# A change to a kernel

A Trainium2 kernel in raw Bass. Each change is traced through the code before it is run; then its result is given, and at the end why.

## The inputs

From the reference program:

~~~python
kernel_name = 'mk_metaformer_d1_conv_nchw512_r4_369be5'
_drawn_inputs = setup_inputs
def setup_inputs(seed: int=0):
    np.random.seed(seed)
    _w = jnp.asarray
    def _rec_inputs():
        import jax
        import jax.numpy as jnp
        _gk = jax.random.key(seed)
        x = -0.000125 + 0.9999 * jax.random.normal(jax.random.fold_in(_gk, 1), (16, 128, 16, 16), jnp.float32)
        return x
    x = _rec_inputs()
    def _L0_conv_setup():
        import jax, jax.numpy as jnp
        import numpy as np
        EPS = 1e-08
        def _compute_W(V, C, eps=EPS):
            W = jnp.eye(C, dtype=V.dtype)
            def step(W, v):
                v = v / (jnp.linalg.norm(v) + eps)
                W = W - 2.0 * jnp.outer(v, v @ W)
                return (W, None)
            W, _ = jax.lax.scan(step, W, V)
            return W
        key = jax.random.key(seed)
        k1, k2 = jax.random.split(key)
        x = jax.random.normal(k1, (16, 128, 16, 16), dtype=jnp.float32)
        V = jax.random.normal(k2, (32, 128), dtype=jnp.float32)
        return {'x': x, 'V': V}
    _L0_conv_all = _L0_conv_setup()
    _L0_conv_in = {k: v for k, v in _L0_conv_all.items() if k in ('V',)}
    del _L0_conv_all
    def _L0_ffn_setup():
        import jax, jax.numpy as jnp
        import numpy as np
        NUM_EXPERTS = 32
        GROUP_SIZE = 4
        NUM_GROUPS = NUM_EXPERTS // GROUP_SIZE
        C_CAP = 1.0
        key = jax.random.key(seed)
        ks = jax.random.split(key, 5)
        B, S, H = (16, 512, 128)
        D_FF = int(H * 4 * (2.0 / 3.0))
        x = jax.random.normal(ks[0], (B, S, H), dtype=jnp.float32)
        W_router = jax.random.normal(ks[1], (H, NUM_EXPERTS), dtype=jnp.float32) * (1.0 / np.sqrt(H))
        b_router = jnp.zeros((NUM_EXPERTS,), dtype=jnp.float32)
        W_up = jax.random.normal(ks[2], (NUM_GROUPS, H, D_FF), dtype=jnp.float32) * (1.0 / np.sqrt(H))
        b_up = jnp.zeros((NUM_GROUPS, D_FF), dtype=jnp.float32)
        W_down = jax.random.normal(ks[3], (NUM_EXPERTS, D_FF, H), dtype=jnp.float32) * (1.0 / np.sqrt(D_FF))
        b_down = jnp.zeros((NUM_EXPERTS, H), dtype=jnp.float32)
        return {'x': x, 'W_router': W_router, 'b_router': b_router, 'W_up': W_up, 'b_up': b_up, 'W_down': W_down, 'b_down': b_down}
    _L0_ffn_all = _L0_ffn_setup()
    _L0_ffn_in = {k: v for k, v in _L0_ffn_all.items() if k in ('W_router', 'b_router', 'W_up', 'b_up', 'W_down', 'b_down')}
    del _L0_ffn_all
    return {'x': x, 'L0_conv_V': _L0_conv_in['V'], 'L0_ffn_W_router': _L0_ffn_in['W_router'], 'L0_ffn_b_router': _L0_ffn_in['b_router'], 'L0_ffn_W_up': _L0_ffn_in['W_up'], 'L0_ffn_b_up': _L0_ffn_in['b_up'], 'L0_ffn_W_down': _L0_ffn_in['W_down'], 'L0_ffn_b_down': _L0_ffn_in['b_down']}
def setup_inputs(seed=0):
    import zlib
    import numpy as np
    out = dict(_drawn_inputs(seed))
    spreads = {'L0_ffn_b_router': (0.0, 0.8), 'L0_ffn_b_up': (0.0, 0.8), 'L0_ffn_b_down': (0.0, 0.765)}
    factors = {}
    for name, (base, spread) in spreads.items():
        noise = np.random.default_rng([zlib.crc32(name.encode()), seed]).standard_normal(out[name].shape)
        drawn = base * np.exp(spread * noise) if base else spread * noise
        out[name] = jnp.asarray(drawn.astype(out[name].dtype))
    for name, factor in factors.items():
        out[name] = (out[name] * factor).astype(out[name].dtype)
    return out
~~~

## The kernel

This version passes the check below. Parts that the changes do not touch are left out, as marked.

~~~python
import numpy as np
from contextlib import ExitStack
import concourse.bass as bass
from concourse import mybir
IMAGES, C, SIDE = 16, 128, 16
PIX = SIDE * SIDE
TOK = IMAGES * PIX
E = 32
K = TOK // E
GROUPS = 8
PER = E // GROUPS
DFF = 341
HH = 32
P = 128
CH = TOK // 512
TPC = 4
TILES = TOK // P
ROW = C + E
FF = [(0, 128), (128, 128), (256, DFF - 256)]
FR = DFF - 256
LEVELS = HH.bit_length() - 1
FLOOR = 2.0 ** -102
FULL_EXP_ROUNDS, FULL_MAN_ROUNDS = 7, 23
QUARTERS = P // E
BLOCKS = 4
CANDS = 8 * QUARTERS * BLOCKS
DEPTH = 32
LIFT = 33 / 32
C32 = {}
_at = 0
for _n, _w in [("ident", P), ("centre", P), ("two_eye", HH), ("merge", LEVELS * HH), ("merge0", HH), ("tile_start", 1), ("slot_col", 1)]:
    C32[_n] = (_at, _at + _w)
    _at += _w
C32_COLS = _at
# ... lines 35 to 41 left out
XAHEAD = 4
XSLOTS = (3, 2, 2, 2, 1, 1, 1, 1, 1)
ACT_STATS = (2, 3, 4, 5, 6)
DVE_STATS = tuple(g for g in range(CH) if g not in ACT_STATS)
LATE_STATS = 4
SCALE_LAG = 3
KEYS_LAG = 6
FIRST_FINDS = 8
ON_PE = 6
SCATTERED = E - ON_PE
HOTS = 3
INTO = tuple((SCATTERED - 1 - e) % 2 for e in range(SCATTERED))
AHEAD = E
UNIT_SIZES = (2, 2, 4, 4, 4, 4, 4, 4, 4)
UNITS = tuple((sum(UNIT_SIZES[:k]), n) for k, n in enumerate(UNIT_SIZES))
UNIT_OF = tuple(k for k, n in enumerate(UNIT_SIZES) for _ in range(n))
def finds_before_up(k, j):
    downed = UNITS[k - 1][0] if k else 0
    return min(E, FIRST_FINDS + downed + 3 * k + j + 1)
def finds_before_down(e):
    ups = 3 * min(UNIT_OF[e] + 2, len(UNITS))
    return min(E, FIRST_FINDS + e + ups + 1)
# ... lines 64 to 92 left out
def metaformer_block(nc, x, V, w_router, b_router, w_up, b_up, w_down, b_down, c32, c16, ch16, ccol, out):
    f32, f16, bf16, i32 = mybir.dt.float32, mybir.dt.float16, mybir.dt.bfloat16, mybir.dt.int32
    ALU, ACT, AX = mybir.AluOpType, mybir.ActivationFunctionType, mybir.AxisListType
    rows = nc.dram_tensor("token_rows", (TOK, ROW), f32, kind="Internal").ap()
    acc = [nc.dram_tensor(f"acc{i}", (TOK, C), f32, kind="Internal").ap() for i in range(2)]
    ctx = ExitStack()
    with ctx:
        def sb(name, shape, dt=f32):
            return ctx.enter_context(nc.sbuf_tensor(name, shape, dt))
        def pb(name, shape, dt=f32):
            return ctx.enter_context(nc.psum_tensor(name, shape, dt))
        def sem(name):
            return ctx.enter_context(nc.semaphore(name))
        k32 = sb("k32", [P, C32_COLS])
        k16 = sb("k16", [P, C16_COLS], f16)
        kh16 = sb("kh16", [P, CH16_COLS], f16)
        def c_(name, n=P):
            return k32[0:n, slice(*C32[name])]
        ident, centre = c_("ident"), c_("centre")
# ... lines 112 to 119 left out
        X = sb("X", [P, CH, 512])
# ... lines 121 to 123 left out
        v_t = sb("v_t", [P, HH])
# ... lines 125 to 132 left out
        cb = sb("cb", [P, C + E])
        warm = sb("warm", [1, 2])
        router = sb("router", [P, E])
        router_b = sb("router_b", [P, E])
        stage_w = sb("stage_w", [P, C + 2 * E])
# ... lines 138 to 145 left out
        mv2 = sb("mv2", [P, CH, TPC, 2])
        ve2 = sb("ve2", [P, CH, TPC])
        rs2 = sb("rs2", [P, CH, TPC])
        mhalf = sb("mhalf", [P, TPC])
        shift2 = sb("shift2", [P, CH, TPC])
        x1 = sb("x1", [P, TILES, C])
        xf = sb("xf", [P, TILES, C])
# ... lines 153 to 155 left out
        S = sb("S", [P, TILES, E])
# ... lines 157 to 192 left out
        after = sb("after", [P, GROUPS, P], f16)
# ... lines 194 to 210 left out
        pr = act[:, 1, :, :].rearrange("p j n -> p (j n)")[:, 0:CH * P].rearrange("p (g u e) -> p g u e", g=CH, u=TPC)
        y0, y1, ysum, yo = x1, xf, x1, X
        columns = wide16[:, :, :].rearrange("p i n -> p (i n)")
        def hot(k):
            w = wdn[:, (k % HOTS) * 8:(k % HOTS + 1) * 8, :, :]
            return w.rearrange("p e j c -> p (e j c)").bitcast(bf16)
        rest = key[:, :, :].rearrange("p g n -> p (g n)")[:, 0:ON_PE * C].rearrange("p (k c) -> p k c", k=ON_PE)
        S16 = S[:, :, :].rearrange("p t e -> p (t e)").bitcast(bf16)
        parts = [S16[:, 0:ON_PE * C], S16[:, CH * P:CH * P + ON_PE * C], zero[:, :].bitcast(bf16)[:, 0:ON_PE * C]]
        parts = [t.rearrange("p (k c) -> p k c", k=ON_PE) for t in parts]
        PZ = pb("PZ", [P, 4, 512])
        PT = pb("PT", [P, 2, 512])
        PM = pb("PM", [P, 2, 512])
        s_const = sem("constants_loaded")
        s_const16 = sem("counting_constants_loaded")
        s_v = sem("v_loaded")
        s_router = sem("router_loaded")
        s_x = [sem(f"x_loaded{g}") for g in range(CH)]
        s_wup = sem("w_up_loaded")
        s_wdn = sem("w_down_loaded")
        s_bup = sem("b_up_loaded")
        s_zero = sem("zero_ready")
        s_set = sem("w_setup_pe")
        s_setv = sem("w_setup_dve")
        s_vc = sem("v_products_ready")
        s_seta = sem("w_setup_act")
        s_fill = sem("fills_ready")
        s_wst = sem("stage_w_ready")
        s_wones = sem("warm_one_ready")
        s_top8 = sem("top8_ready")
        s_top8t = sem("top8_transposed")
        s_top8ts = sem("top8_transposed_in_sbuf")
# ... lines 243 to 265 left out
        dch = sem("dve_chain")
        ach = sem("act_chain")
        pch = sem("pool_chain")
        s_xt = sem("x_transposed")
        s_xts = sem("x_transposed_in_sbuf")
        s_z = sem("mixed_ready")
        s_st1 = sem("channel_stats_ready")
        s_rs1 = sem("channel_rstd_ready")
        s_x1 = sem("residual_ready")
        s_st2 = sem("token_stats_ready")
        s_sta = sem("channel_square_sums_ready")
        s_xf = sem("normalised_ready")
        s_zfree = sem("mixed_used")
        s_lg = sem("logits_ready")
        s_exp = sem("exp_ready")
        s_S = sem("softmax_ready")
        s_sT = sem("softmax_transposed")
        s_key = sem("keys_ready")
        s_rows_x = sem("rows_x_stored")
        s_rows_s = sem("rows_s_stored")
        s_acc0 = sem("acc0_filled")
        s_acc1 = sem("acc1_filled")
        s_sum = sem("count_sums_ready")
        s_tie = sem("tie_totals_ready")
        s_tieb = sem("tie_bases_ready")
# ... lines 291 to 298 left out
        s_idx = sem("indices_ready")
        s_g = [sem(f"gathered{k}") for k in range(len(UNITS))]
        s_gT = sem("gathered_transposed")
        s_gTs = sem("gathered_transposed_in_sbuf")
# ... lines 303 to 320 left out
        acc_v = [a.rearrange("(p g u) c -> g p u c", g=CH, u=TPC) for a in acc]
        def out_bank(g):
            return (PZ[:, 0, :], PZ[:, 1, :], PT[:, 0, :], PT[:, 1, :], PM[:, 0, :], PM[:, 1, :], PZ[:, 2, :], PZ[:, 3, :])[g]
        def down_bank(e):
            return (PZ[:, 2, 0:C], PZ[:, 3, 0:C], PM[:, 1, 0:C])[e % 3]
        def b4(t):
            return t.unsqueeze(2).to_broadcast([P, TPC, E])
        def per_chunk(t, g):
            return t[:, g * TPC:(g + 1) * TPC, :]
        @block.sync
        def _(sp):
            sp.dma_start(v_raw[:, :], V).then_inc(s_v, 16)
            sp.dma_start(k32[:, :], c32).then_inc(s_const, 16)
            for g in range(CH):
                sp.dma_start(X[:, g, :].rearrange("p (u n) -> p u n", u=TPC), x_v[g // 2, g % 2]).then_inc(s_x[g], 16)
            sp.dma_start(k16[:, :], c16).then_inc(s_const16, 16)
            sp.dma_start(kh16[:, :], ch16).then_inc(s_const16, 16)
            sp.dma_start(wup[:, :, :], w_up.rearrange("g c f -> c g f")).then_inc(s_wup, 16)
            for j, (f0, fn) in enumerate(FF):
                sp.dma_start(bup[0:fn, j, :], b_up[f0:f0 + fn, :]).then_inc(s_bup, 16)
            for j in range(2):
                sp.dma_start(wdn[:, :, j, :], w_down[:, j * P:(j + 1) * P, :].rearrange("e f c -> f e c")).then_inc(s_wdn, 16)
            sp.dma_start(wdn2[0:FR, :, :], w_down[:, 2 * P:DFF, :].rearrange("e f c -> f e c")).then_inc(s_wdn, 16)
            sp.dma_start(wdn2[FR:FR + 1, :, :], b_down.rearrange("(o e) c -> o e c", o=1)).then_inc(s_wdn, 16)
            sp.wait_ge(s_zero, 1)
            for q in range(4):
                sp.dma_start(acc[1][q * 1024:(q + 1) * 1024, :].rearrange("(p k) c -> p (k c)", p=P), zero[:, :]).then_inc(s_acc1, 16)
            for g in range(CH + 2):
                if g < CH:
                    sp.wait_ge(s_x1, TPC * (g + 1))
                    sp.dma_start(acc_v[0][g], per_chunk(x1, g)).then_inc(s_acc0, 16)
                if g >= 2:
                    sp.wait_ge(s_S, g - 1)
                    sp.dma_start(rows_v[g - 2, :, :, C:ROW], per_chunk(S, g - 2)).then_inc(s_rows_s, 16)
            for g in range(CH):
                sp.wait_ge(s_xf, g + 1)
                sp.dma_start(rows_v[g, :, :, 0:C], per_chunk(xf, g)).then_inc(s_rows_x, 16)
            sp.wait_ge(s_idx, 1)
            sp.dma_start(columns, ccol.to_broadcast([P, TOK])).then_inc(s_col, 16)
            sp.wait_ge(s_sc[0], 16 * INTO.count(0))
            for g in range(CH):
                sp.dma_start(per_chunk(y0, g), acc_v[0][g]).then_inc(s_y[g], 16)
            for g in range(CH):
                sp.wait_ge(s_yo, g + 1)
                sp.dma_start(out_v[g // 2, g % 2], yo[:, g, :].rearrange("p (u n) -> p u n", u=TPC)).then_inc(s_out, 16)
            sp.wait_ge(s_out, 16 * CH)
        @block.gpsimd
        def _(pool):
            nch = [0]
            def link(ins):
                nch[0] += 1
                ins.then_inc(pch, 1)
                pool.wait_ge(pch, nch[0])
            link(nc.gpsimd.memset(mhalf[:, :], -0.5))
            nc.gpsimd.memset(zero[:, :], 0.0).then_inc(s_zero, 1)
            pool.wait_ge(s_const16, 32)
            nc.gpsimd.tensor_scalar(same_guess[:, :], same_expert, LIFT / (QUARTERS * BLOCKS), None, ALU.mult).then_inc(s_same, 1)
            def channel_rstd(g):
                if g in ACT_STATS:
                    pool.wait_ge(s_sta, ACT_STATS.index(g) + 1)
                    link(nc.gpsimd.tensor_scalar(ve1[:, g, :], sq_sum1[:, g, :], 1.0 / C, 1e-6, ALU.mult, ALU.add))
                else:
                    pool.wait_ge(s_st1, TPC * (DVE_STATS.index(g) + 1))
                    link(nc.gpsimd.tensor_scalar(ve1[:, g, :], mv1[:, g, :, 1], 1e-6, None, ALU.add))
                nc.gpsimd.tensor_tensor(rs1[:, g, :], ve1[:, g, :], mhalf[:, :], ALU.pow).then_inc(s_rs1, 1)
            for g in range(XAHEAD):
                channel_rstd(g)
            for g in range(CH + SCALE_LAG):
                if g < CH:
                    pool.wait_ge(s_st2, g + 1)
                    link(nc.gpsimd.tensor_tensor(rs2[:, g, :], ve2[:, g, :], mhalf[:, :], ALU.pow))
                    pool.wait_ge(s_zfree, g + 1)
                    L = lg[:, g, :, :]
                    link(nc.gpsimd.tensor_tensor(L, L, b4(rs2[:, g, :]), ALU.mult))
                    if g == 0:
                        pool.wait_ge(s_router, 32)
                    nc.gpsimd.tensor_tensor(L, L, router_b[:, :].unsqueeze(1).to_broadcast([P, TPC, E]), ALU.subtract).then_inc(s_bias, 1)
                if 2 <= g < 2 + CH - XAHEAD:
                    channel_rstd(XAHEAD - 2 + g)
                if g >= SCALE_LAG:
                    h = g - SCALE_LAG
                    pool.wait_ge(s_smr, h + 1)
                    nc.gpsimd.tensor_tensor(per_chunk(S, h), pr[:, h, :, :], b4(rsm[:, h, :]), ALU.mult).then_inc(s_S, 1)
            pool.wait_ge(s_S, CH)
            nc.gpsimd.memset(act[64:P, :, 2, :], 1.0).then_inc(s_fill, 1)
            def gather(e):
                pool.wait_ge(s_idx, e + 1)
                nc.gpsimd.indirect_dma_start(
                    out=xg[:, e, :], out_offset=None, in_=rows[:, :],
                    in_offset=bass.IndirectOffsetOnAxis(ap=idx[:, e:e + 1], axis=0)).then_inc(s_g[UNIT_OF[e]], 16)
            def scatter(e):
                pool.wait_ge(s_eo, e + 1)
                i = INTO[e]
                if e >= 2:
                    pool.wait_ge(s_sc[i], 16 * INTO[:e].count(i))
                nc.gpsimd.indirect_dma_start(
                    out=acc[i][:, :], out_offset=bass.IndirectOffsetOnAxis(ap=idx[:, e:e + 1], axis=0),
                    in_=eo[:, e, :], in_offset=None, compute_op=ALU.add).then_inc(s_sc[i], 16)
            pool.wait_ge(s_rows_x, 16 * CH)
            pool.wait_ge(s_rows_s, 16 * CH)
            pool.wait_ge(s_acc0, 16 * CH)
            pool.wait_ge(s_acc1, 16 * 4)
            for e in range(AHEAD):
                gather(e)
# ... lines 425 to 429 left out
                e += 1
            while e < SCATTERED:
                scatter(e)
                e += 1
        @block.scalar
        def _(a):
            nch = [0]
            def link(ins):
                nch[0] += 1
                ins.then_inc(ach, 1)
                a.wait_ge(ach, nch[0])
            a.dma_start(router[:, :], w_router).then_inc(s_router, 16)
            a.dma_start(router_b[:, :], b_router.rearrange("(o e) -> o e", o=1).to_broadcast([P, E])).then_inc(s_router, 16)
            a.wait_ge(s_wones, 1)
            nc.scalar.activation(warm[:, 1:2], warm[:, 0:1], ACT.Sqrt)
            a.wait_ge(s_vsq, 1)
            nc.scalar.activation(v_norm[:, 1:2], v_norm[:, 0:1], ACT.Sqrt).then_inc(s_seta, 1)
            def copy_x(g):
                a.wait_ge(s_xt, g + 1)
                if g in ACT_STATS:
                    for u in range(TPC):
                        ins = nc.scalar.activation(xT[:, g, u, :], PT[:, g % 2, u * P:(u + 1) * P], ACT.Copy,
                                                   accum_out=sum1[:, g, u:u + 1])
                    ins.then_inc(s_xts, 1)
                    a.wait_ge(s_xts, g + 1)
                    link(nc.scalar.activation(neg_mean1[:, g, :], sum1[:, g, :], ACT.Copy, scale=-1.0 / C))
                    for u in range(TPC):
                        ins = nc.scalar.activation(xf[:, g * TPC + u, :], xT[:, g, u, :], ACT.Square, bias=neg_mean1[:, g, u:u + 1],
                                                   accum_out=sq_sum1[:, g, u:u + 1])
                    ins.then_inc(s_sta, 1)
                else:
                    nc.scalar.activation(xT[:, g, :, :], PT[:, g % 2, :].rearrange("p (u c) -> p u c", u=TPC), ACT.Copy).then_inc(s_xts, 1)
            def exps(g):
                a.wait_ge(s_lg, g + 1)
                for u in range(TPC):
                    ins = nc.scalar.activation(pr[:, g, u, :], lg[:, g, u, :], ACT.Exp, bias=mn[:, g, u:u + 1], scale=-1.0,
                                               accum_out=sm[:, g, u:u + 1])
                ins.then_inc(s_exp, 1)
            for g in range(XAHEAD):
                copy_x(g)
            def keys(g):
                a.wait_ge(s_sT, g + 1)
                nc.scalar.activation(key[:, g, :], PM[:, g % 2, 0:P], ACT.Copy, bias=FLOOR).then_inc(s_key, 1)
# ... lines 473 to 485 left out
            while done < CH:
                keys(done)
                done += 1
            def normalise(g):
                for u in range(TPC):
                    t = g * TPC + u
                    ins = nc.scalar.activation(xf[:, t, :], x1[:, t, :], ACT.Identity, bias=shift2[:, g, u:u + 1], scale=rs2[:, g, u:u + 1])
                ins.then_inc(s_xf, 1)
            a.wait_ge(s_shift, 1)
            normalise(0)
            a.wait_ge(s_high, 1)
            with nc.allow_low_precision(reason="a sum of at most CH * P signs is exact in float16"):
                nc.scalar.activation(junk_a[:, :], keys2, ACT.Sign, bias=high[:, 0:1], scale=-1.0, accum_out=cnt_a[:, 0:1]).then_inc(s_cnta, 1)
            for g in range(1, CH - 1):
                normalise(g)
            a.wait_ge(s_selp, 2)
            nc.scalar.activation(selT[:, 1, :], PT[:, 1, :], ACT.Copy).then_inc(s_selp2, 1)
            normalise(CH - 1)
            a.wait_ge(s_base, 2)
            for g in range(GROUPS // 2, GROUPS):
                nc.scalar.activation(cum[:, g, 0:P], PZ[:, 1, (g - GROUPS // 2) * P:(g - GROUPS // 2 + 1) * P], ACT.Identity,
                                     bias=base[:, g:g + 1]).then_inc(s_cuma, 1)
            nc.scalar.activation(warm[:, 1:2], warm[:, 0:1], ACT.Silu)
            for k, (e0, n) in enumerate(UNITS):
                a.wait_ge(s_gT, k + 1)
                if k >= 2:
                    a.wait_ge(s_up, 3 * (k - 1))
                nc.scalar.activation(xgT[:, k % 2, 0:n * P], PT[:, 0, 0:n * P], ACT.Copy).then_inc(s_gTs, 1)
                if k == 0:
                    a.wait_ge(s_bup, 48)
                    a.wait_ge(s_fill, 1)
                for j, (f0, fn) in enumerate(FF):
                    a.wait_ge(s_up, 3 * k + j + 1)
                    if k >= 2 and j == 0:
                        a.wait_ge(s_dn, UNITS[k - 1][0])
                    src = PT[0:fn, 1, 0:n * P] if (3 * k + j) % 2 == 0 else PM[0:fn, 0, 0:n * P]
                    nc.scalar.activation(act[0:fn, k % 2, j, 0:n * P], src, ACT.Silu, bias=bup[0:fn, j, e0 // PER:e0 // PER + 1]).then_inc(s_act, 1)
            a.wait_ge(s_rows_x, 16 * CH)
            a.wait_ge(s_sc[1], 16 * INTO.count(1))
            for g in range(CH):
                a.dma_start(per_chunk(y1, g), acc_v[1][g]).then_inc(s_y[g], 16)
            for g in range(CH):
                a.wait_ge(s_yT, g + 1)
                nc.scalar.activation(yo[:, g, :], out_bank(g), ACT.Copy).then_inc(s_yo, 1)
        @block.vector
        def _(v):
            nch = [0]
            def link(ins):
                nch[0] += 1
                ins.then_inc(dch, 1)
                v.wait_ge(dch, nch[0])
            tiles, waiting = [0], []
            def join_stats1():
                if waiting:
                    g, u, at = waiting.pop()
                    v.wait_ge(dch, at)
                    nc.vector.bn_aggr(mv1[:, g, u, :], bn1[:, g, u, :]).then_inc(s_st1, 1)
            def stats1(n=1):
                for _ in range(n):
                    join_stats1()
                    g, u = DVE_STATS[tiles[0] // TPC], tiles[0] % TPC
                    if u == 0:
                        v.wait_ge(s_xts, g + 1)
                    nc.vector.bn_stats(bn1[:, g, u, :], xT[:, g, u, :]).then_inc(dch, 1)
                    nch[0] += 1
                    waiting.append((g, u, nch[0]))
                    tiles[0] += 1
            nc.vector.memset(warm[:, 0:1], 1.0).then_inc(s_wones, 1)
            v.wait_ge(s_v, 16)
            nc.vector.scalar_tensor_tensor(v_sq[:, :], v_raw[:, :], 1.0, v_raw[:, :], ALU.mult, ALU.mult, accum_out=v_norm[:, 0:1]).then_inc(s_vsq, 1)
            v.wait_ge(s_const, 16)
            nc.vector.tensor_copy(cb[:, 0:C], centre)
            v.wait_ge(s_set, 1)
            nc.vector.tensor_scalar(cb[:, C:C + E], PM[:, 1, 0:E], -1.0, None, ALU.mult)
            nc.vector.tensor_scalar(stage_w[:, C + E:C + 2 * E], PM[:, 1, 0:E], -1.0, None, ALU.mult).then_inc(s_setv, 1)
            v.wait_ge(s_seta, 1)
            link(nc.vector.tensor_scalar(v_norm[:, 1:2], v_norm[:, 1:2], 1e-8, None, ALU.add))
            link(nc.vector.reciprocal(v_norm[:, 2:3], v_norm[:, 1:2]))
            nc.vector.tensor_scalar(v_vb[:, 0:C], v_raw[:, :], v_norm[:, 2:3], None, ALU.mult).then_inc(s_setv, 1)
            v.wait_ge(s_set, 2)
            nc.vector.tensor_copy(v_t[:, :], PM[:, 0, 0:HH]).then_inc(s_setv, 1)
            v.wait_ge(s_set, 3)
            nc.vector.tensor_tensor(gm[:, :, :], PM[0:HH, 1, 0:HH].unsqueeze(1).to_broadcast([HH, LEVELS, HH]),
                                    c_("merge", HH).rearrange("p (l h) -> p l h", l=LEVELS), ALU.mult)
            link(nc.vector.tensor_tensor(g0[:, :], PM[0:HH, 1, 0:HH], c_("merge0", HH), ALU.mult))
            nc.vector.scalar_tensor_tensor(Tt[:, :], gm[:, 0, :], -4.0, c_("two_eye", HH), ALU.mult, ALU.add)
            nc.vector.scalar_tensor_tensor(Tm[:, :], g0[:, :], -4.0, c_("two_eye", HH), ALU.mult, ALU.add).then_inc(s_setv, 1)
            v.wait_ge(s_set, 4)
            nc.vector.tensor_copy(v_c[:, :], PZ[0:HH, 0, 0:C])
            nc.vector.tensor_copy(v_vb[:, C:C + E], PZ[0:HH, 0, C:C + E]).then_inc(s_vc, 1)
            for l in range(1, LEVELS):
                if l > 2:
                    stats1()
                v.wait_ge(s_set, 3 + 2 * l)
                nc.vector.tensor_copy(Am[:, :], PM[0:HH, 0, 0:HH]).then_inc(s_setv, 1)
                if l > 1:
                    stats1()
                v.wait_ge(s_set, 4 + 2 * l)
                nc.vector.tensor_tensor(Tm[:, :], Tm[:, :], PM[0:HH, 1, 0:HH], ALU.subtract)
                nc.vector.tensor_tensor(Tt[:, :], Tt[:, :], PM[0:HH, 1, HH:2 * HH], ALU.subtract).then_inc(s_setv, 1)
            n = 2 + 2 * LEVELS
            stats1(1)
            v.wait_ge(s_set, n + 1)
            nc.vector.tensor_copy(t_vb[:, :], PM[0:HH, 0, 0:C + E]).then_inc(s_setv, 1)
            stats1(2)
            join_stats1()
            v.wait_ge(s_set, n + 2)
            nc.vector.tensor_tensor(stage_w[:, 0:C + E], cb[:, :], PM[:, 1, 0:C + E], ALU.subtract).then_inc(s_wst, 1)
            def zview(g, lo, n):
                return PZ[:, 2 * (g % 2):2 * (g % 2) + 2, 0:2 * (C + 2 * E)].rearrange("p k (w c) -> p k w c", w=2)[:, :, :, lo:lo + n]
            def residual(g):
                v.wait_ge(s_rs1, g + 1)
                for u in range(TPC):
                    if u % 2 == 0:
                        v.wait_ge(s_z, 2 * g + u // 2 + 1)
                    z = PZ[:, 2 * (g % 2) + u // 2, (u % 2) * (C + 2 * E):(u % 2) * (C + 2 * E) + C]
                    nc.vector.scalar_tensor_tensor(x1[:, g * TPC + u, :], z, rs1[:, g, u:u + 1], xT[:, g, u, :],
                                                   ALU.mult, ALU.add).then_inc(s_x1, 1)
            def stats2(g):
                v.wait_ge(s_x1, TPC * (g + 1))
                for u in range(TPC):
                    ins = nc.vector.bn_stats(bn2[:, g, u, :], x1[:, g * TPC + u, :])
                nch[0] += 1
                ins.then_inc(dch, 1)
                return nch[0]
            def aggregate(g, at):
                v.wait_ge(dch, at)
                for u in range(TPC):
                    ins = nc.vector.bn_aggr(mv2[:, g, u, :], bn2[:, g, u, :])
                nch[0] += 1
                ins.then_inc(dch, 1)
                return nch[0]
            def for_rstd(g, at):
                v.wait_ge(dch, at)
                nc.vector.tensor_scalar(ve2[:, g, :], mv2[:, g, :, 1], 1e-5, None, ALU.add).then_inc(s_st2, 1)
            def b22(t):
                return t.rearrange("p (k w) -> p k w", k=2).unsqueeze(3).to_broadcast([P, 2, 2, E])
            def logits(g):
                L22 = lg[:, g, :, :].rearrange("p (k w) e -> p k w e", k=2)
                nc.vector.tensor_tensor(L22, zview(g, C, E), b22(rs1[:, g, :]), ALU.mult).then_inc(dch, 1)
                nch[0] += 1
                return nch[0]
            def logits_sum(g, at):
                L22 = lg[:, g, :, :].rearrange("p (k w) e -> p k w e", k=2)
                v.wait_ge(dch, at)
                nc.vector.tensor_tensor(L22, L22, zview(g, C + E, E), ALU.add).then_inc(s_zfree, 1)
            def largest(g):
                v.wait_ge(s_bias, g + 1)
                nc.vector.tensor_reduce(mn[:, g, :], lg[:, g, :, :], AX.X, ALU.min).then_inc(s_lg, 1)
            def softmax_scale(g):
                v.wait_ge(s_exp, g + 1)
                nc.vector.reciprocal(rsm[:, g, :], sm[:, g, :]).then_inc(s_smr, 1)
            def block(t, b):
                return t[:, b * (CH * P // BLOCKS):(b + 1) * (CH * P // BLOCKS)]
            def leading(b):
                v.wait_ge(s_key, (b + 1) * CH // BLOCKS)
                link(nc.vector.max(lead[:, b, :], block(keys2, b)))
                nc.vector.tensor_copy(eighth[:, b:b + 1], lead[:, b, 7:8]).then_inc(s_lead, 1)
            for g in range(CH + SCALE_LAG):
# ... lines 645 to 658 left out
                if g == CH + 1:
                    nc.vector.scalar_tensor_tensor(shift2[:, :, :], mv2[:, :, :, 0], -1.0, rs2[:, :, :], ALU.mult, ALU.mult).then_inc(s_shift, 1)
                    leading(0)
                if g == CH + 2:
# ... lines 663 to 670 left out
            for b in range(BLOCKS):
                nc.vector.scalar_tensor_tensor(block(upto, b), block(keys2, b), high[:, 0:1], block(keys2, b), ALU.is_le, ALU.mult).then_inc(dch, 1)
                nch[0] += 1
            for b in range(BLOCKS):
                v.wait_ge(dch, nch[0] - BLOCKS + 1 + b)
                nc.vector.max(top8[:, b, :], block(upto, b)).then_inc(s_top8, 1)
            v.wait_ge(s_top8t, 1)
            nc.vector.tensor_copy(top8t[:, :], PT[0:8 * BLOCKS, 0, 0:P]).then_inc(s_top8ts, 1)
            v.wait_ge(s_cands, 1)
            link(nc.vector.tensor_copy(cands[:, 0, :], PT[0:E, 1, 0:CANDS]))
# ... lines 681 to 696 left out
            nc.vector.tensor_copy(thr_row[:, :].rearrange("p (u e) -> p u e", u=QUARTERS),
                                  PT[0:1, 0, 0:E].unsqueeze(1).to_broadcast([1, QUARTERS, E])).then_inc(s_thrrow, 1)
            v.wait_ge(s_nmissed, 1)
            nc.vector.tensor_copy(flag[:, :], PM[0:1, 1, 0:1]).then_inc(s_flag, 1)
# ... lines 701 to 711 left out
                def full_link(ins, i=0, each=0):
                    nfull[0] += 1
                    ins.then_inc(s_full, 1)
                    v.wait_ge(s_full, i * each + nfull[0])
                def full_count(n):
                    nc.vector.tensor_scalar(gt, keys2, above[:, 0:1], None, ALU.is_ge, ALU.add, accum_out=cnt[:, 0:1]).then_inc(s_fcnt, 1)
                    v.wait_ge(s_fsum, n)
# ... lines 719 to 744 left out
            link(nc.vector.tensor_copy(tot[:, :], PZ[:, 0:2, :].rearrange("p k (g n) -> p (k g) n", n=P)[:, :, P - 1]))
            nc.vector.tensor_copy(cum[:, :, P:P + 1], c_("tile_start").unsqueeze(1).to_broadcast([P, GROUPS, 1])).then_inc(s_tot, 1)
            v.wait_ge(s_base, 1)
            ins = nc.vector.tensor_copy(base[:, :], PM[:, 1, 0:GROUPS])
# ... lines 749 to 753 left out
            def one_hot(g):
                link(nc.vector.tensor_scalar(after[:, g, :], slots16, base[:, g:g + 1], None, ALU.is_ge))
                nc.vector.scalar_tensor_tensor(onehot[:, g, :], slots16, bend[:, g:g + 1], after[:, g, :], ALU.is_lt, ALU.mult).then_inc(s_oh, 1)
            def token_number(e):
                v.wait_ge(s_find, e + 1)
                link(nc.vector.tensor_scalar(junk2[:, :], PZ[:, e % 2, 0:P], c_("slot_col"), None, ALU.is_le, ALU.add,
                                             accum_out=below[:, e:e + 1]))
                nc.vector.scalar_tensor_tensor(idx[:, e:e + 1], below[:, e:e + 1], float(TILES), PZ[:, e % 2, P:P + 1],
                                               ALU.mult, ALU.add).then_inc(s_idx, 1)
                if e % PER == PER - 1 and e // PER + 2 < GROUPS:
                    one_hot(e // PER + 2)
            def token_onehot(k):
                if k >= HOTS:
                    v.wait_ge(s_hotu, k - HOTS + 1)
                nc.vector.tensor_scalar(hot(k), columns, slot_token[:, k:k + 1], None, ALU.is_equal).then_inc(s_hot, 1)
            def split(lo, hi):
                r = slice(lo, hi)
                whole = eo[:, SCATTERED + lo:SCATTERED + hi, :]
                link(nc.vector.tensor_copy(parts[0][:, r, :], whole))
                link(nc.vector.tensor_tensor(rest[:, r, :], whole, parts[0][:, r, :], ALU.subtract))
                link(nc.vector.tensor_copy(parts[1][:, r, :], rest[:, r, :]))
                nc.vector.tensor_tensor(parts[2][:, r, :], rest[:, r, :], parts[1][:, r, :], ALU.subtract).then_inc(s_part, 1)
            one_hot(0)
            one_hot(1)
            found = 0
            for e in range(E):
                while found < finds_before_down(e):
                    token_number(found)
                    found += 1
                    if found == E:
                        v.wait_ge(s_idx, E)
                        link(nc.vector.tensor_scalar(slot_token[:, :], idx[:, SCATTERED:E], -float(TOK // 2), None, ALU.add))
                if e == SCATTERED:
                    v.wait_ge(s_col, 16)
# ... lines 788 to 794 left out
                v.wait_ge(s_dn, e + 1)
                nc.vector.tensor_scalar(eo[:, e, :], down_bank(e), xg[:, e, C + e:C + e + 1], None, ALU.mult).then_inc(s_eo, 1)
            v.wait_ge(s_eo, E)
            split(ON_PE // 2, ON_PE)
            for k in range(HOTS, ON_PE):
                token_onehot(k)
            for g in range(CH):
                v.wait_ge(s_y[g], 32)
                nc.vector.tensor_tensor(per_chunk(ysum, g), per_chunk(y0, g), per_chunk(y1, g), ALU.add).then_inc(s_ys, 1)
        @block.tensor
        def _(pe):
            mm = nc.tensor.matmul
            tiles = [0]
            def x_transpose(n=1):
                for _ in range(n):
                    g, u = tiles[0] // TPC, tiles[0] % TPC
                    tiles[0] += 1
                    if u == 0:
                        pe.wait_ge(s_x[g], 16)
                        if g >= 2:
                            pe.wait_ge(s_xts, g - 1)
                    ins = nc.tensor.transpose(PT[:, g % 2, u * P:(u + 1) * P], X[:, g, u * P:(u + 1) * P], ident)
                    if u == TPC - 1:
                        ins.then_inc(s_xt, 1)
            pe.wait_ge(s_const, 16)
            pe.wait_ge(s_router, 32)
            v_n = v_vb[:, 0:C]
            mm(PM[:, 1, 0:E], centre, router[:, :], start=True, stop=True).then_inc(s_set, 1)
            pe.wait_ge(s_setv, 2)
            nc.tensor.transpose(PM[:, 0, 0:HH], v_n, c_("ident", HH)[:, 0:HH]).then_inc(s_set, 1)
            x_transpose(1)
            pe.wait_ge(s_setv, 3)
            mm(PM[0:HH, 1, 0:HH], v_t[:, :], v_t[:, :], start=True, stop=True).then_inc(s_set, 1)
            mm(PZ[0:HH, 0, 0:C + E], v_t[:, :], cb[:, :], start=True, stop=True).then_inc(s_set, 1)
            x_transpose(XSLOTS[0])
            for l in range(1, LEVELS):
                pe.wait_ge(s_setv, 2 + 2 * l)
                mm(PM[0:HH, 0, 0:HH], gm[:, l, :], Tm[:, :], start=True, stop=True).then_inc(s_set, 1)
                x_transpose(XSLOTS[2 * l - 1])
                pe.wait_ge(s_setv, 3 + 2 * l)
                mm(PM[0:HH, 1, 0:HH], Tt[:, :], Am[:, :], start=True, stop=True)
                mm(PM[0:HH, 1, HH:2 * HH], Am[:, :], Tt[:, :], start=True, stop=True).then_inc(s_set, 1)
                x_transpose(XSLOTS[2 * l])
            n = 2 + 2 * LEVELS
            pe.wait_ge(s_setv, n)
            pe.wait_ge(s_vc, 1)
            mm(PM[0:HH, 0, 0:C + E], Tt[:, :], v_vb[:, :], start=True, stop=True).then_inc(s_set, 1)
            x_transpose(1)
            pe.wait_ge(s_setv, n + 1)
            mm(PM[:, 1, 0:C + E], v_c[:, :], t_vb[:, :], start=True, stop=True).then_inc(s_set, 1)
            x_transpose(XAHEAD * TPC - tiles[0])
            def keys_transpose(g):
                pe.wait_ge(s_S, g + 1)
                if g >= 2:
                    pe.wait_ge(s_key, g - 1)
                nc.tensor.transpose(PM[:, g % 2, 0:P], per_chunk(S, g).rearrange("p u e -> p (u e)"), ident).then_inc(s_sT, 1)
            pe.wait_ge(s_wst, 1)
            for g in range(CH + KEYS_LAG):
                if g < CH:
                    if g >= 2:
                        pe.wait_ge(s_zfree, g - 1)
                    W_ = C + 2 * E
                    for u in range(TPC):
                        ins = mm(PZ[:, 2 * (g % 2) + u // 2, (u % 2) * W_:(u % 2 + 1) * W_], X[:, g, u * P:(u + 1) * P], stage_w[:, :],
                                 start=True, stop=True)
                        if u % 2:
                            ins.then_inc(s_z, 1)
# ... lines 862 to 867 left out
            pe.wait_ge(s_xts, CH)
            for b in range(BLOCKS):
                pe.wait_ge(s_lead, b + 1)
                ins = mm(PT[:, 1, 0:1], same_guess[:, :], eighth[:, b:b + 1], start=(b == 0), stop=(b == BLOCKS - 1))
            ins.then_inc(s_guess, 1)
            pe.wait_ge(s_cnta, 1)
            mm(PM[:, 0, 0:1], same_expert_m2, cnt_a[:, 0:1], start=True, stop=True).then_inc(s_sum, 1)
            pe.wait_ge(s_top8, BLOCKS)
            nc.tensor.transpose(PT[0:8 * BLOCKS, 0, 0:P], top8[:, :, :].rearrange("p b r -> p (b r)"), ident).then_inc(s_top8t, 1)
            pe.wait_ge(s_top8ts, 1)
            for u in range(QUARTERS):
# ... lines 879 to 882 left out
            pe.wait_ge(s_thr, 1)
            nc.tensor.transpose(PT[0:1, 0, 0:E], thr32[:, :], ident[0:E, 0:E]).then_inc(s_thrt, 1)
            pe.wait_ge(s_missed, 1)
            for j in range(1, 4):
                ins = mm(PM[0:1, 1, 0:1], missed[0:E, j:j + 1], ones16[0:E, :], start=j == 1, stop=j == 3)
            ins.then_inc(s_nmissed, 1)
            pe.wait_ge(s_thrrow, 1)
            nc.tensor.transpose(PT[:, 1, 0:1], thr_row[:, :], ident[0:1, 0:1]).then_inc(s_thrcol, 1)
            pe.wait_ge(s_flag, 1)
            failed = pe.alloc_register("failed_pe")
            pe.reg_load(failed, flag[0:1, 0:1])
            with pe.If_ne(failed, 0):
                with pe.Fori(0, FULL_EXP_ROUNDS + FULL_MAN_ROUNDS) as i:
                    pe.wait_ge(s_fcnt, i + 1)
                    mm(PM[:, 0, 0:1], same_expert, cnt[:, 0:1], start=True, stop=True).then_inc(s_fsum, 1)
                pe.wait_ge(s_fcnt, FULL_EXP_ROUNDS + FULL_MAN_ROUNDS + 1)
                mm(PM[:, 1, 0:1], same_expert, cnt[:, 0:1], start=True, stop=False)
                pe.wait_ge(s_tie, 1)
                mm(PM[:, 1, 0:1], earlier_u, tie_tot[:, :], start=False, stop=True).then_inc(s_tieb, 1)
                pe.wait_ge(s_fsel, 1)
            def select_transpose(half, g):
                return mm(PT[:, half, :].rearrange("p (x g) -> p g x", g=CH)[:, g, :], sel[:, g * P:(g + 1) * P],
                          by_expert[:, half * P // 2:(half + 1) * P // 2], start=True, stop=True)
# ... lines 906 to 922 left out
            pe.wait_ge(s_tot, 1)
            mm(PM[:, 1, 0:GROUPS], earlier_tile, tot[:, :], start=True, stop=True).then_inc(s_base, 1)
            def find(e):
                g, q = e // PER, e % PER
                pe.wait_ge(s_oh, g + 1)
                if e == 0:
                    pe.wait_ge(s_cuma, GROUPS // 2)
                if e >= 2:
                    pe.wait_ge(s_idx, e - 1)
                r = slice(q * TILES, (q + 1) * TILES)
                mm(PZ[:, e % 2, 0:P + 1], onehot[r, g, :], cum[r, g, 0:P + 1], start=True, stop=True).then_inc(s_find, 1)
            finds = [0]
            def find_up_to(n):
                while finds[0] < n:
                    find(finds[0])
                    finds[0] += 1
            find_up_to(FIRST_FINDS)
            def gathered_transpose(k):
                e0, n = UNITS[k]
                pe.wait_ge(s_g[k], 16 * n)
                if k >= 1:
                    pe.wait_ge(s_gTs, k)
                for q in range(n):
                    ins = nc.tensor.transpose(PT[:, 0, q * P:(q + 1) * P], xg[:, e0 + q, 0:C], ident)
                ins.then_inc(s_gT, 1)
            def up(k):
                e0, n = UNITS[k]
                pe.wait_ge(s_gTs, k + 1)
                for j, (f0, fn) in enumerate(FF):
                    at = 3 * k + j
                    find_up_to(finds_before_up(k, j))
                    if at >= 2:
                        pe.wait_ge(s_act, at - 1)
                    dst = PT[0:fn, 1, 0:n * P] if at % 2 == 0 else PM[0:fn, 0, 0:n * P]
                    mm(dst, wup[:, e0 // PER, f0:f0 + fn], xgT[:, k % 2, 0:n * P], start=True, stop=True).then_inc(s_up, 1)
            def down(k):
                e0, n = UNITS[k]
# ... lines 960 to 981 left out
            pe.wait_ge(s_idx, E)
            pe.wait_ge(s_act, 3 * len(UNITS))
            pe.wait_ge(s_eo, E)
            for k in range(ON_PE):
# ... lines 986 to 996 left out
_INS = ["x", "L0_conv_V", "L0_ffn_W_router", "L0_ffn_b_router", "L0_ffn_W_up", "L0_ffn_b_up", "L0_ffn_W_down", "L0_ffn_b_down"]
def kernel(**inputs):
# ... lines 999 to 1005 left out
    args = [nc.dram_tensor(f"in_{n}", a.shape, mybir.dt.from_np(a.dtype), kind="ExternalInput").ap() for n, a in arrays.items()]
    out = nc.dram_tensor("out_0", (IMAGES, C, PIX), mybir.dt.float32, kind="ExternalOutput").ap()
# ... lines 1008 to 1011 left out
~~~

## The check

Each version is built for the chip and then run in the instruction-level simulator with its race detector on. The run must end, and the outputs must be finite and agree with the reference within bounds. A version can fail by a data race, a semaphore race, a deadlock, NaN or inf, wrong values, a read of memory that it has not written, or a refusal by the build. The simulator fills memory that was never written with NaN and refuses most reads of bytes that still belong to an earlier tile.

## Change 1, to the kernel above

~~~diff
--- before.py
+++ after.py
@@ -221,10 +221,12 @@
         PZ = pb("PZ", [P, 4, 512])
         PT = pb("PT", [P, 2, 512])
         PM = pb("PM", [P, 2, 512])
-        s_const = sem("constants_loaded")
+        s_const = sem("identities_loaded")
+        s_merge = sem("merge_constants_loaded")
         s_const16 = sem("counting_constants_loaded")
         s_v = sem("v_loaded")
         s_router = sem("router_loaded")
+        s_router_b = sem("router_bias_loaded")
         s_x = [sem(f"x_loaded{g}") for g in range(CH)]
         s_wup = sem("w_up_loaded")
         s_wdn = sem("w_down_loaded")
@@ -275,6 +277,7 @@
         s_st2 = sem("token_stats_ready")
         s_sta = sem("channel_square_sums_ready")
         s_xf = sem("normalised_ready")
+        s_xfp = sem("normalised_by_pool_ready")
         s_zfree = sem("mixed_used")
         s_lg = sem("logits_ready")
         s_exp = sem("exp_ready")
@@ -330,7 +333,8 @@
         @block.sync
         def _(sp):
             sp.dma_start(v_raw[:, :], V).then_inc(s_v, 16)
-            sp.dma_start(k32[:, :], c32).then_inc(s_const, 16)
+            sp.dma_start(k32[:, 0:2 * P], c32[:, 0:2 * P]).then_inc(s_const, 16)
+            sp.dma_start(k32[:, 2 * P:C32_COLS], c32[:, 2 * P:C32_COLS]).then_inc(s_merge, 16)
             for g in range(CH):
                 sp.dma_start(X[:, g, :].rearrange("p (u n) -> p u n", u=TPC), x_v[g // 2, g % 2]).then_inc(s_x[g], 16)
             sp.dma_start(k16[:, :], c16).then_inc(s_const16, 16)
@@ -352,8 +356,11 @@
                 if g >= 2:
                     sp.wait_ge(s_S, g - 1)
                     sp.dma_start(rows_v[g - 2, :, :, C:ROW], per_chunk(S, g - 2)).then_inc(s_rows_s, 16)
-            for g in range(CH):
-                sp.wait_ge(s_xf, g + 1)
+            for g in (0, CH - 1, 1, 2, 3, 4, CH - 2, 5):
+                if g < CH - 2:
+                    sp.wait_ge(s_xf, g + 1)
+                else:
+                    sp.wait_ge(s_xfp, CH - g)
                 sp.dma_start(rows_v[g, :, :, 0:C], per_chunk(xf, g)).then_inc(s_rows_x, 16)
             sp.wait_ge(s_idx, 1)
             sp.dma_start(columns, ccol.to_broadcast([P, TOK])).then_inc(s_col, 16)
@@ -393,7 +400,7 @@
                     L = lg[:, g, :, :]
                     link(nc.gpsimd.tensor_tensor(L, L, b4(rs2[:, g, :]), ALU.mult))
                     if g == 0:
-                        pool.wait_ge(s_router, 32)
+                        pool.wait_ge(s_router_b, 16)
                     nc.gpsimd.tensor_tensor(L, L, router_b[:, :].unsqueeze(1).to_broadcast([P, TPC, E]), ALU.subtract).then_inc(s_bias, 1)
                 if 2 <= g < 2 + CH - XAHEAD:
                     channel_rstd(XAHEAD - 2 + g)
@@ -401,8 +408,17 @@
                     h = g - SCALE_LAG
                     pool.wait_ge(s_smr, h + 1)
                     nc.gpsimd.tensor_tensor(per_chunk(S, h), pr[:, h, :, :], b4(rsm[:, h, :]), ALU.mult).then_inc(s_S, 1)
+            def normalise(g):
+                link(nc.gpsimd.tensor_tensor(per_chunk(xf, g), per_chunk(x1, g), mv2[:, g, :, 0].unsqueeze(2).to_broadcast([P, TPC, C]), ALU.subtract))
+                nc.gpsimd.tensor_tensor(per_chunk(xf, g), per_chunk(xf, g), rs2[:, g, :].unsqueeze(2).to_broadcast([P, TPC, C]),
+                                        ALU.mult).then_inc(s_xfp, 1)
+            pool.wait_ge(s_sta, len(ACT_STATS))
+            normalise(CH - 1)
+            pool.wait_ge(s_top8, BLOCKS)
+            normalise(CH - 2)
             pool.wait_ge(s_S, CH)
             nc.gpsimd.memset(act[64:P, :, 2, :], 1.0).then_inc(s_fill, 1)
+            pool.wait_ge(s_fill, 1)
             def gather(e):
                 pool.wait_ge(s_idx, e + 1)
                 nc.gpsimd.indirect_dma_start(
@@ -439,7 +455,7 @@
                 ins.then_inc(ach, 1)
                 a.wait_ge(ach, nch[0])
             a.dma_start(router[:, :], w_router).then_inc(s_router, 16)
-            a.dma_start(router_b[:, :], b_router.rearrange("(o e) -> o e", o=1).to_broadcast([P, E])).then_inc(s_router, 16)
+            a.dma_start(router_b[:, :], b_router.rearrange("(o e) -> o e", o=1).to_broadcast([P, E])).then_inc(s_router_b, 16)
             a.wait_ge(s_wones, 1)
             nc.scalar.activation(warm[:, 1:2], warm[:, 0:1], ACT.Sqrt)
             a.wait_ge(s_vsq, 1)
@@ -496,11 +512,10 @@
             a.wait_ge(s_high, 1)
             with nc.allow_low_precision(reason="a sum of at most CH * P signs is exact in float16"):
                 nc.scalar.activation(junk_a[:, :], keys2, ACT.Sign, bias=high[:, 0:1], scale=-1.0, accum_out=cnt_a[:, 0:1]).then_inc(s_cnta, 1)
-            for g in range(1, CH - 1):
+            for g in range(1, CH - 2):
                 normalise(g)
             a.wait_ge(s_selp, 2)
             nc.scalar.activation(selT[:, 1, :], PT[:, 1, :], ACT.Copy).then_inc(s_selp2, 1)
-            normalise(CH - 1)
             a.wait_ge(s_base, 2)
             for g in range(GROUPS // 2, GROUPS):
                 nc.scalar.activation(cum[:, g, 0:P], PZ[:, 1, (g - GROUPS // 2) * P:(g - GROUPS // 2 + 1) * P], ACT.Identity,
@@ -553,17 +568,17 @@
             nc.vector.memset(warm[:, 0:1], 1.0).then_inc(s_wones, 1)
             v.wait_ge(s_v, 16)
             nc.vector.scalar_tensor_tensor(v_sq[:, :], v_raw[:, :], 1.0, v_raw[:, :], ALU.mult, ALU.mult, accum_out=v_norm[:, 0:1]).then_inc(s_vsq, 1)
-            v.wait_ge(s_const, 16)
-            nc.vector.tensor_copy(cb[:, 0:C], centre)
-            v.wait_ge(s_set, 1)
-            nc.vector.tensor_scalar(cb[:, C:C + E], PM[:, 1, 0:E], -1.0, None, ALU.mult)
-            nc.vector.tensor_scalar(stage_w[:, C + E:C + 2 * E], PM[:, 1, 0:E], -1.0, None, ALU.mult).then_inc(s_setv, 1)
             v.wait_ge(s_seta, 1)
             link(nc.vector.tensor_scalar(v_norm[:, 1:2], v_norm[:, 1:2], 1e-8, None, ALU.add))
             link(nc.vector.reciprocal(v_norm[:, 2:3], v_norm[:, 1:2]))
             nc.vector.tensor_scalar(v_vb[:, 0:C], v_raw[:, :], v_norm[:, 2:3], None, ALU.mult).then_inc(s_setv, 1)
+            v.wait_ge(s_set, 1)
+            nc.vector.tensor_copy(v_t[:, :], PM[:, 0, 0:HH]).then_inc(s_setv, 1)
             v.wait_ge(s_set, 2)
-            nc.vector.tensor_copy(v_t[:, :], PM[:, 0, 0:HH]).then_inc(s_setv, 1)
+            nc.vector.tensor_copy(cb[:, 0:C], centre)
+            nc.vector.tensor_scalar(cb[:, C:C + E], PZ[:, 2, 0:E], -1.0, None, ALU.mult).then_inc(s_setv, 1)
+            nc.vector.tensor_scalar(stage_w[:, C + E:C + 2 * E], PZ[:, 2, 0:E], -1.0, None, ALU.mult)
+            v.wait_ge(s_merge, 16)
             v.wait_ge(s_set, 3)
             nc.vector.tensor_tensor(gm[:, :, :], PM[0:HH, 1, 0:HH].unsqueeze(1).to_broadcast([HH, LEVELS, HH]),
                                     c_("merge", HH).rearrange("p (l h) -> p l h", l=LEVELS), ALU.mult)
@@ -817,15 +832,16 @@
                     if u == TPC - 1:
                         ins.then_inc(s_xt, 1)
             pe.wait_ge(s_const, 16)
-            pe.wait_ge(s_router, 32)
             v_n = v_vb[:, 0:C]
-            mm(PM[:, 1, 0:E], centre, router[:, :], start=True, stop=True).then_inc(s_set, 1)
+            pe.wait_ge(s_setv, 1)
+            nc.tensor.transpose(PM[:, 0, 0:HH], v_n, c_("ident", HH)[:, 0:HH]).then_inc(s_set, 1)
+            pe.wait_ge(s_router, 16)
+            mm(PZ[:, 2, 0:E], centre, router[:, :], start=True, stop=True).then_inc(s_set, 1)
             pe.wait_ge(s_setv, 2)
-            nc.tensor.transpose(PM[:, 0, 0:HH], v_n, c_("ident", HH)[:, 0:HH]).then_inc(s_set, 1)
+            mm(PM[0:HH, 1, 0:HH], v_t[:, :], v_t[:, :], start=True, stop=True).then_inc(s_set, 1)
+            pe.wait_ge(s_setv, 3)
+            mm(PZ[0:HH, 0, 0:C + E], v_t[:, :], cb[:, :], start=True, stop=True).then_inc(s_set, 1)
             x_transpose(1)
-            pe.wait_ge(s_setv, 3)
-            mm(PM[0:HH, 1, 0:HH], v_t[:, :], v_t[:, :], start=True, stop=True).then_inc(s_set, 1)
-            mm(PZ[0:HH, 0, 0:C + E], v_t[:, :], cb[:, :], start=True, stop=True).then_inc(s_set, 1)
             x_transpose(XSLOTS[0])
             for l in range(1, LEVELS):
                 pe.wait_ge(s_setv, 2 + 2 * l)
~~~

### Trace

1. Hunks, in order.
- Semaphores: new `s_merge`, `s_router_b`, `s_xfp`; `s_const` renamed.
- SP: `k32` load split at column 256 (`s_const`, `s_merge`).
- SP: `xf` stores reordered; chunks 7 and 6 gated by `s_xfp`.
- Pool: bias wait moves to `s_router_b`.
- Pool: new `normalise` for chunks 7 and 6 (`xf`, `x1`, `mv2`, `rs2`, `s_sta`, `s_top8`); new wait on `s_fill`.
- ACT: `router_b` load increments `s_router_b`.
- ACT: normalises only chunks 0..5.
- DVE: setup reordered; router product read from `PZ[:, 2]`; `s_setv` increment moves from the `stage_w` write to the `cb` write; `s_merge` wait.
- PE: setup reordered; router matmul goes to `PZ[:, 2, 0:E]`.

2. Constant split. `ident` is columns 0..127 and `centre` 128..255, so both lie in the first DMA. `two_eye`, `merge`, `merge0`, `tile_start`, `slot_col` lie in the second. Rows are 1024 bytes and (32+160+32+2)·4 = 904 bytes. Does every reader follow its load? PE keeps `pe.wait_ge(s_const, 16)`. DVE lost `v.wait_ge(s_const, 16)`, yet its `tensor_copy(cb[:, 0:C], centre)` follows `v.wait_ge(s_set, 2)`, and both PE increments were issued behind PE's `s_const` wait. The printed readers of the second part are all DVE instructions after `v.wait_ge(s_merge, 16)`. Each semaphore has one DMA and is awaited at the full 16, which the Trainium skill ("DMA: Bandwidth & Descriptors") gives as the only value meaning all data landed.

3. Router split. `s_router` now has one DMA: `pe.wait_ge(s_router, 16)` precedes the only printed read of `router`. `s_router_b` has one DMA: `pool.wait_ge(s_router_b, 16)` at g = 0 precedes the subtract. No wait for 32 on `s_router` survives in the printed lines.

4. Setup counts. `s_setv`: 1 = `v_vb[:, 0:C]`, 2 = `v_t`, 3 = `cb[:, C:C+E]`, 4 = `Tm`. `s_set`: 1 = transpose into `PM[:, 0]`, 2 = router matmul, 3 = Gram into `PM[0:32, 1]`, 4 = `PZ[0:32, 0]`. PE needs setv 1 for set 1, setv 2 for set 3, setv 3 for set 4. DVE needs set 1 for setv 2, set 2 for setv 3, set 3 for setv 4. No cycle. Totals before the level loop are still four and four: l = 1 waits `s_setv` 4 and `s_set` 5, l = 4 waits 10 and 11, as before.

5. Can different increments meet a wait? `s_set` is incremented only by PE and `s_setv` only by DVE. Set 1 and set 2 are consecutive PE instructions; the Trainium skill ("PSUM — Partial Sum Buffer") states that matmuls start and complete in program order and that the VectorE queue is strict FIFO. Setv 2 and 3 are separated by `v.wait_ge(s_set, 2)`, setv 3 and 4 by `s_set` 3. Each value names one instruction.

6. PSUM banks. `PZ` is 4 banks, `PT` 2, `PM` 2; `PZ[:, 2]` is a bank of its own. DVE copies `v_t` from `PM[:, 0]` while PE writes `PZ[:, 2]`: different banks. DVE reads `PZ[:, 2]` twice while PE writes `PM[:, 1]`, `PZ[:, 0]` and `PT`: different again. The Gram matmul into `PM[:, 1]` is now that bank's first access. The next write of `PM[0:32, 0]` waits for setv 4, above setv 2. The next printed write of `PZ[:, 2]` is mixing chunk g = 1, bank `2 * (g % 2) + 0` = 2, behind `pe.wait_ge(s_wst, 1)`, which a far later DVE instruction raises.

7. The `stage_w[:, C+E:C+2E]` write now carries no increment. PE reads `stage_w` after `s_wst`, raised by the later DVE write of `stage_w[:, 0:C+E]`, with several linked waits between on the same in-order queue. Likewise `cb[:, 0:C]` is written immediately before the instruction raising setv 3, in columns 0..127 against 128..159, so the two do not overlap and PE reads both after setv 3. DVE's own read of `cb` follows `v.wait_ge(s_set, n + 2)`, downstream of setv 3.

8. Pool `normalise` values and operands. ACT computes `x1·rs2 + shift2` with `shift2 = −mean·rs2`; Pool computes `(x1 − mean)·rs2`, equal up to fp32 rounding. All operands are fp32 in SBUF, shape [128, 4, 128]; `mv2[:, g, :, 0]` has steps 2 and 0 in the free dims. GPSIMD touches no PSUM here.

9. Inputs of `normalise(7)`. `mv2[:, 7]` and `x1` tiles 28..31: Pool passed `pool.wait_ge(s_st2, 8)` at g = 7; `for_rstd` waits on `dch` for `aggregate`, which waits for `stats2`, which waits `s_x1 >= 32`. `rs2[:, 7]` is Pool's own linked write. Chunk 6 is covered by `s_st2` 7. The calling loop is partly left out.

10. Earlier writers of `xf`. The ACT `Square` writes `xf` tiles of chunks 2..6 and raises `s_sta` once per chunk; `pool.wait_ge(s_sta, 5)` covers chunk 6, and chunk 7 has no such write. The subtract is linked before the in-place multiply. ACT's remaining chunks 0..5 are disjoint tiles. Whether an unprinted buffer such as `upto` aliases `xf` cannot be told; those definitions are left out. `normalise(7)` runs earlier than before, with no `s_top8` wait, so this stays the open point.

11. Stores. Order 0, 7, 1, 2, 3, 4, 6, 5 names all eight chunks. Waits: `s_xf` 1; `s_xfp` 8−7 = 1; `s_xf` 2..5; `s_xfp` 8−6 = 2; `s_xf` 6. ACT raises `s_xf` six times (chunk 0, then `range(1, 6)`), so value g+1 is chunk g. Pool raises `s_xfp` for chunk 7, then chunk 6. The two increments are separated by the linked subtract of chunk 6. `s_rows_x` still reaches 128.

12. Deadlock? Pool's wait on `s_top8 >= 4` needs DVE's `max`, which needs keys (`s_S`, issued earlier by Pool) and `high`. It needs neither `s_fill`, `s_rows_x` nor `s_xfp` in the printed lines. `s_fill` is awaited by ACT only at unit 0, after gathers. SP's earlier loop waits on `s_x1` and `s_S` only. `pool.wait_ge(s_fill, 1)` awaits Pool's own single increment.

13. Later reuse. `y1 = xf` is loaded after `a.wait_ge(s_rows_x, 128)`, hence after both Pool chunks were stored. `y0 = x1` is loaded by SP after it passed `s_xfp` 2 and `s_xf` 6, so the ACT and Pool reads of `x1` are done. The `act` fill still follows `pool.wait_ge(s_S, CH)`. The removed ACT `normalise(7)` carried no waits.

14. Weighing. No fault was found in the printed lines. The riskiest new access is Pool's write of `xf` chunk 6 over ACT's `Square` output, closed by `pool.wait_ge(s_sta, len(ACT_STATS))`; next is the unflagged read of `PZ[:, 2]`, closed by `pe.wait_ge(s_wst, 1)`. An unseen alias of `xf` is the remaining risk. The forecast is a pass.

Verdict before the run: it passes the check (chance of passing: 80 in 100).

### Result

The version failed with a data race.

~~~text
RaceCondition: Serialization hazard (Pool instruction with Q7 core 4 writing SBUF partitions 64-79 then Pool instruction with Q7 core 0 writing SBUF partitions 64-79): the earlier instruction is Pool instruction #60 and engine Pool is only synchronized with Pool instructions through #59 when the current instruction issues; two Q7 cores both reading, or both writing, the same 16 SBUF partitions at the same time can corrupt data and hang the Pool engine (seen on trn2 hardware). Make the Pool engine wait for the earlier instruction's completion before it issues the current one.
Earlier instruction:
I-273 :  PL TensorTensor wait:S[pool_chain]>=27 out=[dt.float32@xf_set+3072:[[4096, 128], [1, 512]]] in=[dt.float32@xf_set+3072:[[4096, 128], [1, 512]], dt.float32@rs2_set+24:[[32, 128], [1, 4], [0, 128]]] op=AluOpType.mult  update:S[normalised_by_pool_ready]++1
Current instruction:
I-275 :  PL Memset wait:S[softmax_ready]>=8 out=[dt.float32@act_set+197632:[[3072, 64], [1536, 2], [1, 512]]] mode=Const constant=1065353216  update:S[fills_ready]++1
~~~

## Trying a fix

The message names Pool instruction #60, the multiply of `normalise(CH - 2)`: `xf_set+3072` is column 24 * 128, chunk 6. It starts at partition 0, so Q7 core 4 writes partitions 64-79. The current instruction is the memset of `act[64:P, :, 2, :]`. Its operand starts at partition 64, so core 0 writes 64-79. The bytes differ, but the cores meet on those partitions. The `link` of the subtract orders Pool only through #59. `pool.wait_ge(s_S, CH)` counts earlier multiplies, and the added `pool.wait_ge(s_fill, 1)` comes after the memset. The new call `normalise(CH - 2)` set the fault off. One repair is to hold the memset until #60 completes; its existing increment is the second of `s_xfp`. Both `normalise` calls start at partition 0, so no other wait is needed between them.

~~~diff
--- before.py
+++ after.py
@@ -418,4 +418,5 @@
             normalise(CH - 2)
             pool.wait_ge(s_S, CH)
+            pool.wait_ge(s_xfp, 2)
             nc.gpsimd.memset(act[64:P, :, 2, :], 1.0).then_inc(s_fill, 1)
             pool.wait_ge(s_fill, 1)
~~~

`s_xfp` reaches 2 only when both multiplies have completed, so core 0 cannot start the memset while core 4 still writes partitions 64-79. Both increments are Pool's own and issued earlier, so no deadlock arises and no count changes. The memset stays behind `s_S` and before the `s_fill` wait. The remaining risk is a race hidden by the early stop, likely over an unprinted alias of `xf`; a pass is expected. Chance of passing: 88 in 100.

The patched version passed the check.

The run confirms that the added wait closes the reported hazard and that no further fault shows in the check; the patched version was not run on a chip. The patch cures the fault. It gives up only the overlap of chunk 6's multiply with the memset, which was the hazard itself, and keeps the whole change. The wait could equally stand directly before `pool.wait_ge(s_S, CH)`.

## Why change 1 failed

The deciding rule comes from the message: two Q7 cores must not both read, or both write, the same 16 SBUF partitions at once. In the original kernel `pool.wait_ge(s_S, CH)` protected the memset, because the eighth `s_S` increment came from the Pool instruction directly before it.

The Trainium skill ("GPSIMD Engine Reference") agrees that consecutive Pool instructions are no barrier between cores. On a chip, whether the two cores meet depends on timing.

The trace in hindsight. Step 13 has a sentence that is true as written but stops short: "The `act` fill still follows `pool.wait_ge(s_S, CH)`." It did not ask whether the wait still did the same work. The change puts four Pool instructions between the last `s_S` increment and the memset, and the wait says nothing of them.

No step examined the Pool neighbour after `normalise(CH - 2)`. Step 12 met the new `pool.wait_ge(s_fill, 1)`, a self-wait on the other side of that memset, and tested it only for deadlock.

Step 14's "No fault was found" and its ranking of risks follow from this miss. Its sentence that an unseen alias of `xf` is the remaining risk was false, and so was its forecast of a pass: the unguarded pair stood in the printed lines. The `xf` alias left open in steps 10 and 14 was not the reported fault, and the patched version keeps `normalise(CH - 1)` in the same place. The counts in steps 2, 4 and 11 recount correctly.

To carry over. When instructions are inserted on the Pool queue ahead of one that starts at another partition (here 64), work out which Q7 core serves which partitions in each. Where a different core reads, or writes, the same 16 partitions in both instructions, Pool must have waited for the earlier one's completion, even if the tensors differ. An existing wait on a semaphore that Pool itself raises may have been doing that job.
